# A change to a kernel

A Trainium2 kernel in raw Bass. Each change is traced through the code before it is run; then its result is given, and at the end why.

## The kernel

This version passes the check below. Parts that the changes do not touch are left out, as marked.

~~~python
import numpy as np
import concourse.bass as bass
from concourse import mybir
from contextlib import ExitStack
F32 = mybir.dt.float32
BF16 = mybir.dt.bfloat16
I32 = mybir.dt.int32
ALU = mybir.AluOpType
ACT = mybir.ActivationFunctionType
AX = mybir.AxisListType
P = 128
D = 128
HEADS = 8
DH = D // HEADS
TYPES = 3
CTX = 64
EPS = 1e-5
ALIGN = 4
QUAD = 4
RING = 4
DEEP = 8
UNROLL = 8
BEHIND = 3
PIECE = 5
EARLY = 2
GROUP = 16
NEG = -1e30
PAD_NODE = 1 << 20
class Sizes:
    def __init__(self, nodes, edges):
        self.nodes, self.edges = nodes, edges
        self.blocks = -(-nodes // P)
        self.slots = self.blocks + 1
        self.slots += self.slots % 2
        most = (edges + self.blocks * (P - 1 + ALIGN - 1)) // P
        self.tiles = -(-most // P) * P
        self.live = -(-most // QUAD)
        self.edge_end = -(-edges // ALIGN) * ALIGN
        self.windows = self.edge_end // ALIGN + 1
        self.cols = self.tiles // P
# ... lines 41 to 47 stand in the diff
        rest = self.blocks - 1
        self.turns = 1 + max([-(-most // GROUP)] + [-(-(most * (b + 1) // rest) // GROUP) + rest - b for b in range(rest)])
def wait(eng, sem, value):
    if isinstance(value, int) and value <= 0:
        return
    eng.wait_ge(sem, value)
def build(nc, sz, a):
    NB, NS, T = sz.blocks, sz.slots, sz.tiles
    NQ, PARTS = sz.quads, sz.parts
    LIVE = sz.live
    ctx = ExitStack()
    with ctx:
        def sb(name, shape, dt=F32):
            return ctx.enter_context(nc.sbuf_tensor(name, shape, dt))
        def sem(name):
            return ctx.enter_context(nc.semaphore(name))
        def dram(name, shape, dt=F32):
            return nc.dram_tensor(name, shape, dt, kind="Internal").ap()
# ... lines 66 to 72 stand in the diff
        relt = dram("relt", (T, P), BF16)
        X = sb("X", [P, NS, D])
        H = sb("H", [P, NS, D])
        QTR = sb("QTR", [P, NS * D])
        accw = NS * (D + HEADS + 1)
        fw = sz.span + 2
        ACCR = sb("ACCR", [P, max(NS * 2 * D, accw + 4 * sz.span + (PARTS + 4) * HEADS * (GROUP + 2) + 4)])
        FLG = sb("FLG", [P, max(PARTS * fw // 2, 2 * QUAD * 2 * D + T + 2 * P, 3 * T)])
        MV = sb("MV", [P, RING, QUAD, D])
        G = sb("G", [P, RING * QUAD * 2 * D])
        SCR = sb("SCR", [P, 3072])
        S = sb("S", [P, RING, QUAD, P])
        ST = sb("ST", [P, 2, QUAD, P])
        REL = sb("REL", [P, T])
        SRC = sb("SRC", [P, T], I32)
        BROW = sb("BROW", [1, T], I32)
        W = sb("W", [P, TYPES * 3 * D])
        ROWS = sb("ROWS", [P, 5, D])
        ident = sb("ident", [P, P])
        iota = sb("iota", [P, P])
        MASK = sb("MASK", [P, NS, TYPES])
        ALPHA = sb("ALPHA", [P, NS])
        DEG = sb("DEG", [P, NS])
        OUTDEG = sb("OUTDEG", [P, NS])
# ... lines 97 to 103 stand in the diff
        acc2 = ACCR[:, 0:NS * 2 * D].rearrange("p (b d) -> p b d", d=2 * D)
        acc3 = acc2[:, :, 0:D]
        STATS = ACCR[:, 0:NS * 6].rearrange("p (b k) -> p b k", k=6)
        AT = ACCR[:, accw:accw + 2 * sz.span].rearrange("p (r g e) -> p r g e", r=2, e=P)
        FMAX = ACCR[:, accw + 2 * sz.span:accw + 3 * sz.span]
        FMAX2 = ACCR[:, accw + 3 * sz.span:accw + 4 * sz.span]
        flags = FLG[:, 0:PARTS * fw // 2].bitcast(BF16).rearrange("p (m j) -> p m j", m=PARTS)
        LINES = GROUP + 2
        row0 = accw + 4 * sz.span
        brkw = 2 * PARTS * HEADS * LINES
        BRK = ACCR[0:1, row0:row0 + brkw // 2].bitcast(BF16).rearrange("o (m k x) -> o m k x", m=PARTS, k=2)
        row0 += brkw // 2
        TOP = ACCR[0:1, row0:row0 + 2 * HEADS * LINES].rearrange("o (k x) -> o k x", k=2)
        row0 += 2 * HEADS * LINES
        RUN = ACCR[0:1, row0:row0 + 2 * HEADS * LINES + 4]
        BRKC = OUTDEG[:, NS - 2 * PARTS:NS]
        SROW = FLG[0:1, 2 * QUAD * 2 * D:2 * QUAD * 2 * D + T].bitcast(I32)
        TURNS = FLG[0:1, 2 * QUAD * 2 * D + T:2 * QUAD * 2 * D + T + 2 * P].bitcast(I32)
        RHS = FLG[:, 0:2 * QUAD * 2 * D].rearrange("p (r j d) -> p r j d", r=2, j=QUAD)
        G2 = G[:, :].rearrange("p (r j d) -> p r j d", r=RING, j=QUAD)
        G1 = G[:, :].rearrange("p (r j d) -> p r j d", r=DEEP, j=QUAD)
        PSA = ctx.enter_context(nc.psum_tensor("PSA", [P, 2, QUAD, 2 * D], F32))
        PB = [ctx.enter_context(nc.psum_tensor(f"PB{i}", [P, 512], F32)) for i in range(4)]
        PSQ = PSA[:, :, :, :].rearrange("p r j d -> p (r j d)").rearrange("p (r j d) -> p r j d", r=BEHIND + 1, j=QUAD)
        QD = [PB[1 + r][:, :].rearrange("p (j d) -> p j d", j=QUAD) for r in range(2)]
# ... lines 129 to 135 stand in the diff
        consts = sem("consts")
        def edge_sems(n):
            s = {"onehot_ready": sem(f"onehot_ready_{n}")}
            if n != "scores":
                s |= {k: sem(f"{k}_{n}") for k in ("agg_done", "rows_added")}
            if n != "messages":
                s["gathered"] = [sem(f"gathered{r}_{n}") for r in range(DEEP if n in ("degree", "mean") else RING)]
            return s
        block = ctx.enter_context(nc.Block())
        reg_note = "computed on the chip from the tile's position, always in range"
        def at(i, u, d, ring=RING):
            v = u + d
            i = i + v // UNROLL if v // UNROLL else i
            v %= UNROLL
            return i * UNROLL + v, v % ring, i * (UNROLL // ring) + v // ring, v
        def valid(q):
            return not isinstance(q, int) or 0 <= q < NQ
        def live(q):
            return not isinstance(q, int) or 0 <= q < LIVE
        def position(k):
            m, k = divmod(k, GROUP * sz.chunk)
            g, t = divmod(k, GROUP)
            return m * GROUP * sz.chunk + t * sz.chunk + g
        def gathered_by(q, slot, turn):
            if not isinstance(q, int):
                return (turn + 1) * QUAD * 16
            return 16 * sum(position(k) < LIVE * QUAD for n in range(slot, q + 1, RING) for k in range(n * QUAD, n * QUAD + QUAD))
        def steps(eng, fn, trailing, lead=1):
            for i in range(lead):
                for u in range(UNROLL):
                    fn(i, u)
            if sz.iters > lead + 1:
                with eng.Fori(lead, sz.iters - 1) as i:
                    for u in range(UNROLL):
                        fn(i, u)
            for u in range(UNROLL):
                fn(sz.iters - 1, u)
            for u in range(trailing):
                fn(sz.iters, u)
        LAG = sz.part_iters + 1
        hooks = [m * sz.part_iters + LAG for m in range(PARTS)]
        def layer0_steps(eng, fn, hook=None):
            last = sz.iters + LAG
            at_edge = {0, sz.iters, LAG - 1, LAG, last - 1, last} | set(hooks) | set(range(sz.iters - sz.part_iters, sz.iters))
            i = 0
            while i <= last:
                if i in hooks and hook:
                    hook(hooks.index(i))
                on = (i <= sz.iters, i >= LAG)
                if i in at_edge:
# ... lines 186 to 188 left out
                    continue
# ... lines 190 to 218 left out
        def tiles_by(t, more):
            return min(t * GROUP + more, LIVE * QUAD) if isinstance(t, int) else t * GROUP + more
        def after(d):
            return QUAD * (TURNS_ALL - 1) + 2 + d - NQ
        HIST_STEPS = LIVE // 2
# ... lines 224 to 231 left out
        def early_steps(eng, fn, last):
# ... lines 233 to 243 left out
            with eng.Fori(first, sz.iters - 1) as i:
                for u in range(UNROLL):
                    fn(i, u, False)
            for v in range((sz.iters - 1) * UNROLL, FIRST + 2 * (TURNS_ALL - 1) + last + 1):
                fn(v // UNROLL, v % UNROLL, False)
        def group_of(i, u, d):
            v = u + d
            i = i + v // UNROLL if v // UNROLL else i
            return i * (UNROLL * QUAD // GROUP) + (v % UNROLL) // QUAD
# ... lines 253 to 267 left out
        x_loaded = sem("x_loaded")
        w_loaded = sem("w_loaded")
        counted = sem("counted")
        counted_too = sem("counted_too")
        planned = sem("planned")
        reckoned = sem("reckoned")
        windows_in = sem("windows_in")
        KEYS_KNOWN, WINDOWS_KNOWN, TURNS_KNOWN, SIG_IN, FILM_IN, TILES_MASKED, FILM_KNOWN = range(1, 8)
        TOTALS, ORDER_KNOWN, W_COMBINED, TILES_TURNED = range(1, 5)
        turns_in = sem("turns_in")
        tiles_stored = sem("tiles_stored")
        flags_in = sem("flags_in")
        acc_cleared = sem("acc_cleared")
        pool_added = sem("pool_added")
        reordered = sem("reordered")
        scale_in = sem("scale_in")
        scale_out = sem("scale_out")
        rescaled = sem("rescaled")
        rows_in = sem("rows_in")
        sig_out = sem("sig_out")
        stats_taken = sem("stats_taken")
        factors_known = sem("factors_known")
        normed = sem("normed")
        normed_too = sem("normed_too")
        root_in = sem("root_in")
        root_out = sem("root_out")
        hop_in = sem("hop_in")
        hop_out = sem("hop_out")
        exp_in = sem("exp_in")
        exp_out = sem("exp_out")
        w_free = sem("w_free")
        w_next = sem("w_next")
        hist_in = sem("hist_in")
        table_made = sem("table_made")
        table_out = sem("table_out")
# ... lines 303 to 311 stand in the diff
        DSTI = G[:, 0:TC].bitcast(I32)
        DSTF = G[:, T:T + TC]
        DSTK = G[:, T:2 * T]
        SRCW = G[:, 2 * T:3 * T].bitcast(I32).rearrange("p (c e) -> p c e", c=NC)
        DSTW = G[:, 3 * T:3 * T + NC * (P + 1)].bitcast(I32).rearrange("p (c e) -> p c e", c=NC)
        SRCF = SCR[:, 0:T].rearrange("p (c e) -> p c e", c=NC)
        RELF = SCR[:, T:2 * T].rearrange("p (c e) -> p c e", c=NC)
        JUNK = SCR[:, 2 * T:2 * T + TC]
        JUNKA = G[:, 2 * T:2 * T + TC]
        VAL = SCR[:, 2 * T:3 * T].rearrange("p (c e) -> p c e", c=NC)
        STARTS = SCR[:, 2 * T:2 * T + T // 2].bitcast(BF16).rearrange("p (c e) -> p c e", c=NC)
        DKF = DSTK.rearrange("p (c e) -> p c e", c=NC)
        KEYW = G[:, 0:T].rearrange("p (c e) -> p c e", c=NC)
        RELB = G[:, T:T + T // 2].bitcast(BF16).rearrange("p (c e) -> p c e", c=NC)
        q0 = [0]
        def cut(n, dt=F32):
            v = QTR[:, q0[0]:q0[0] + n]
            q0[0] += n
            return v if dt == F32 else v.bitcast(dt)
        ON_ACT = NS * 3 // 5
        half = NE // 2
        thr_half = cut(NE)
        thr, cnt, bf, b16f, tiles_f, zer, cum, rel0, delta = (cut(NE) for _ in range(9))
        bi = cut(NE, I32)
        ti32 = cut(NE, I32)
        ones = cut(P)
        pI, p15, p4 = (cut(1, I32) for _ in range(3))
        p15f, p4f, tp = (cut(1) for _ in range(3))
        cI = cut(NC, I32)
        grp, tpos, bt, st, off = (cut(NC) for _ in range(5))
        wI = cut(NC, I32)
        bI, sI, kI = (OUTDEG[:, k * NC:(k + 1) * NC].bitcast(I32) for k in range(3))
        prev = cut(NC)
        M = cut(NC * NE).rearrange("p (c b) -> p c b", c=NC)
        MD = cut(NC * NE).rearrange("p (c b) -> p c b", c=NC)
        thrI = cut(NE, I32)
        iotaI = cut(P, I32)
        NTI = cut(NS, I32)
# ... lines 350 to 359 left out
        dueI = cut(NE, I32)
        turn_f = cut(2)
        turnI = OUTDEG[:, 3 * NC:3 * NC + 2].bitcast(I32)
# ... lines 363 to 386 left out
        def pe_proj(pe, n):
            s, (ni, w, cols) = proj[n], proj_w[n]
            pe.wait_ge(s["inputs"], 1)
            def step(b, r):
                if has_block(b):
                    pe.wait_ge(s["placed"], b + 1)
                    wait(pe, s["copied"], b - 1)
                    for t in range(ni):
                        last = nc.tensor.transpose(PB[r][:, t * P:(t + 1) * P], MB[:, r, t, :], ident[:, :])
# ... lines 396 to 484 left out
        MIXED = SCR[:, 4 * D:8 * D].rearrange("p (r d) -> p r d", r=2)
        HC = LIVE * QUAD
        LO = FLG[:, 0:HC // 2].bitcast(BF16)
        HI = FLG[:, HC // 2:HC].bitcast(BF16)
        SRCPM = FLG[:, HC:2 * HC].bitcast(I32)
        SRCTMP = FLG[:, 2 * HC:3 * HC].bitcast(I32)
        RELROW = SCR[:, 0:512].bitcast(BF16).rearrange("p (r e) -> p r e", r=2)
        FAR = SCR[:, 512:1024]
        EA = SCR[:, 1024:3072].rearrange("p (r j e) -> p r j e", r=RING, j=QUAD)
        MEANS = SCR[:, 0:4 * D].rearrange("p (r k d) -> p r k d", r=2, k=2)
        TURNED = SCR[:, 4 * D:8 * D].rearrange("p (r k d) -> p r k d", r=2, k=2)
        YB = SCR[:, 8 * D:10 * D].rearrange("p (r d) -> p r d", r=2)
        eps_col, minus_p = small[:, 14:15], small[:, 15:16]
        TS = MASK[:, :, :].rearrange("p b t -> p (b t)")[:, 0:32].rearrange("p (r k) -> p r k", r=2)
        ATP = PB[3][:, 0:P]
        AEP = PB[3][:, P:2 * P]
        HISTP = PB[2][:, 0:NS]
        def registers(eng, row, q, most):
            _, values = nc.values_load_multi_w_load_instructions(
                row[0:1, bass.ds(q * QUAD, QUAD)], engines=[eng.engine], min_val=0, max_val=most,
                skip_runtime_bounds_check_because=reg_note)
            return values
        def turn_block(eng, t, row=0):
            return nc.values_load(TURNS[0:1, bass.ds(row * P + t, 1)], engines=[eng.engine], min_val=0, max_val=NB if row == 0 else NB - 2,
                                  skip_runtime_bounds_check_because=reg_note)
        def line_of(tab, b):
            return tab[:, bass.ds(b, 1), :].rearrange("p o d -> p (o d)")
        def in_order(k):
            m, k = divmod(k, GROUP * sz.chunk)
            t, g = divmod(k, sz.chunk)
            return m * GROUP * sz.chunk + g * GROUP + t
        def ordered(v):
            return v.rearrange("o (m g t) -> o m t g", m=PARTS, t=GROUP)
        def pool_gathers(pool, n, rows, table):
            s = ps[n]
# ... lines 520 to 525 stand in the diff
                        pool.wait_ge(mv_stored[slot], turn * 16)
                    pool.sem_inc(may_go, 1)
                for j in range(QUAD):
                    k = q * QUAD + j if n == 0 else in_order(q * QUAD + j)
                    if n == 0 and position(k) >= LIVE * QUAD:
                        continue
                    nc.gpsimd.indirect_dma_start(
                        out=rows[:, slot, j, :], out_offset=None, in_=table,
                        in_offset=bass.IndirectOffsetOnAxis(ap=SRC[:, k:k + 1], axis=0),
                    ).then_inc(s["gathered"][slot], 16)
        @block.gpsimd
        def _(pool):
            nc.gpsimd.memset(ident[:, :], 0.0).then_inc(consts, 1)
            pool.wait_ge(consts, 1)
            nc.gpsimd.affine_select(out=ident[:, :], in_=ident[:, :], compare_op=ALU.not_equal, fill=1.0,
                                    base=0, pattern=[[-1, P]], channel_multiplier=1)
            nc.gpsimd.iota(iotaI, pattern=[[1, P]], base=0, channel_multiplier=0)
            nc.gpsimd.iota(thrI, pattern=[[P, NE]], base=0, channel_multiplier=0)
            nc.gpsimd.iota(pI, pattern=[[0, 1]], base=0, channel_multiplier=1)
            nc.gpsimd.iota(cI, pattern=[[8, NC]], base=0, channel_multiplier=0).then_inc(c_ready, 1)
            pool.wait_ge(planned, WINDOWS_KNOWN)
            pool.sem_inc(may_go, 1)
            for c in range(NC):
                for src, dst in ((a["src_win"], SRCW), (a["dst_win"], DSTW)):
                    nc.gpsimd.indirect_dma_start(
                        out=dst[:, c, :], out_offset=None, in_=src,
                        in_offset=bass.IndirectOffsetOnAxis(ap=wI[:, c:c + 1], axis=0)).then_inc(windows_in, 16)
            node, steps_done = [P, NS, D], [0]
            def each(out, x, y, op):
                nc.gpsimd.tensor_tensor(out, x, y, op).then_inc(pool_added, 1)
                steps_done[0] += 1
                pool.wait_ge(pool_added, steps_done[0])
            pool.wait_ge(planned, FILM_KNOWN)
            for b in range(0, NS, PIECE):
                some = slice(b, b + PIECE)
                piece = [P, PIECE, D]
                each(acc1[:, some, :], H[:, some, :], bc(ROWS[:, 3, :], piece, 1), ALU.mult)
# ... lines 563 to 575 stand in the diff
            nc.gpsimd.memset(ACCR[:, :], 0.0).then_inc(acc_cleared, 1)
            for r in range(2):
                pool.wait_ge(proj[0]["stored"][r], 16 * NS // 2)
            pool_gathers(pool, 0, G2, tab2)
            pool.wait_ge(ps[1]["rows_added"], T)
            nc.gpsimd.tensor_copy(SCR[:, 0:T].rearrange("p (m t g) -> p m t g", m=PARTS, t=GROUP), ordered(REL[:, :])).then_inc(reordered, 1)
            pool.wait_ge(reordered, 1)
            nc.gpsimd.tensor_copy(REL[:, :], SCR[:, 0:T]).then_inc(reordered, 1)
            pool.wait_ge(table_out, 16)
            pool_gathers(pool, 2, G1, tab1)
            pool.wait_ge(mixed_out, 16 * TURNS_ALL)
            pool_gathers(pool, 3, G2, tab2)
            pool.wait_ge(rows_stored, 16 * TURNS_ALL)
            pool_gathers(pool, 4, G1, tab1)
        def sp_mixed(sp):
            def store(t, r):
                sp.wait_ge(mixed["staged"], t + 1)
                sp.sem_inc(may_go, 1)
                wait(sp, mixed_out, t * 16)
                sp.sem_inc(may_go, 1)
                b = turn_block(sp, t)
                sp.dma_start(tab2[bass.ds(b * P, P), :], MIXED[:, r, :]).then_inc(mixed_out, 16)
            for r in range(2):
                store(r, r)
            with sp.Fori(1, TURNS_ALL // 2) as k:
                for r in range(2):
                    store(k * 2 + r, r)
            if TURNS_ALL % 2:
                store(TURNS_ALL - 1, 0)
        def sp_edge_rows(sp):
            def step(i, u):
                q, slot, turn, v = at(i, u, 0)
                if live(q):
                    wait(sp, gated["pre_done"], q - RING + 1)
# ... lines 610 to 612 left out
                    sp.dma_start(RELROW[:, v % 2, :], reld.rearrange("(q r) e -> q (r e)", r=QUAD)[bass.ds(q, 1), :]
# ... lines 614 to 646 left out
                if messages and valid(q):
                    sp.wait_ge(mv_stored[slot], (turn + 1) * 16)
                    sp.sem_inc(may_go, 1)
                    wait(sp, weighted["weighted"], q - RING + 1)
                    sp.sem_inc(may_go, 1)
                    sp.dma_start(MV[:, slot, :, :].rearrange("p j d -> p (j d)"),
                                 mvd[bass.ds(q, 1), :, :].rearrange("o p f -> (o p) f")).then_inc(mv_loaded[slot], 16)
                q, slot, turn, _ = at(i, u, 0)
                if scores and valid(q):
                    sp.wait_ge(s["gathered"][slot], gathered_by(q, slot, turn))
                    sp.sem_inc(may_go, 1)
                    sp.dma_start(mvd[bass.ds(q, 1), :, :].rearrange("o p (j d) -> (o p) j d", j=QUAD),
                                 G2[:, slot, :, D:2 * D]).then_inc(mv_stored[slot], 16)
            for q in range(EARLY):
                row(q, q)
            layer0_steps(sp, step)
        def row_bc(v, n):
            return v.rearrange("(o n) -> o n", o=1).to_broadcast([P, n])
        @block.sync
        def _(sp):
            sp.dma_start(DSTI, a["dst_pm"]).then_inc(dst_loaded, 16)
            sp.dma_start(X[:, :, :], a["x"].rearrange("(b p) d -> p b d", p=P)).then_inc(x_loaded, 16)
            loads = [
                (WKT, a["wk_t"].rearrange("t m i -> m t i")), (WVT, a["wv_t"].rearrange("t m i -> m t i")),
                (W3[:, :, 2 * D:3 * D], a["wq"].rearrange("t i o -> i t o")),
                (ATTB, a["att"]), (MSGB, a["msg"]), (FILMW, a["film_w"]),
                (CTXC, a["ctx"].rearrange("(c o) -> c o", o=1)), (NTI, a["ntype"]),
                (SKIP[:, 0:3], row_bc(a["skip"], 3)), (PRI8, row_bc(a["pri"], HEADS)),
                (ROWS[:, 1, :], row_bc(a["ln_g"], D)), (ROWS[:, 2, :], row_bc(a["ln_b"], D)),
                (ROWS[:, 3:5, :].rearrange("p a d -> p (a d)"), row_bc(a["film_b"], 2 * D)),
            ]
            with nc.allow_non_contiguous_dma(reason="columns of a few words"):
                for dst, src in loads:
                    sp.dma_start(dst, src).then_inc(w_loaded, 16)
# ... lines 681 to 691 stand in the diff
                sp.wait_ge(tiles_stored, STORES)
                sp.dma_start(BROW[:, :], metad[0:1, :]).then_inc(rows_in, 16)
            sp_proj(sp, 0)
            sp_layer0(sp)
            sp.wait_ge(w_free, 1)
            sp.dma_start(WA, a["wa"].rearrange("t i o -> i t o")).then_inc(w_next, 16)
            flat = a["src_pm"].rearrange("p t -> (p t)")
            sp.dma_start(SRCPM, flat[0:P * HC].rearrange("(p t) -> p t", p=P)).then_inc(hist_in, 16)
            sp.wait_ge(ps[1]["rows_added"], T)
            with nc.allow_non_contiguous_dma(reason="single words"):
                for m in range(PARTS):
                    run = slice(m * GROUP * sz.chunk, (m + 1) * GROUP * sz.chunk)
                    sp.dma_start(BROW[:, run].rearrange("o (t g) -> o t g", t=GROUP),
                                 metad[0:1, run].rearrange("o (g t) -> o t g", t=GROUP)).then_inc(rows_in, 16)
            sp.dma_start(TURNS, turnd.rearrange("k p -> (k p)").unsqueeze(0)).then_inc(turns_in, 16)
            sp.wait_ge(table_made, 1)
            sp.dma_start(tab1.rearrange("(b p) d -> p b d", p=P), H[:, :, :]).then_inc(table_out, 16)
            sp.dma_start(ROWS[:, 0, :], row_bc(a["b_root"], D)).then_inc(w_next, 16)
            for k, name in enumerate(("w_src", "w_msg", "w_dst", "w_root", "w_edge")):
                sp.dma_start(W[:, k * D:(k + 1) * D], a[name]).then_inc(w_next, 16)
            sp.wait_ge(hist_ready, 1)
            with nc.allow_non_contiguous_dma(reason="single words"):
                for m in range(PARTS):
                    run = slice(m * GROUP * sz.chunk, (m + 1) * GROUP * sz.chunk)
                    sp.dma_start(SROW[:, run].rearrange("o (t g) -> o t g", t=GROUP),
                                 metad[1:2, run].rearrange("o (g t) -> o t g", t=GROUP)).then_inc(srow_in, 16)
            sp.wait_ge(srow_in, 16 * PARTS)
            sp.wait_ge(turns_in, 16)
            sp_mixed(sp)
            sp.wait_ge(mixed_out, 16 * TURNS_ALL)
            for k, name in enumerate(("w_l", "w_r")):
                sp.dma_start(W[:, k * D:(k + 1) * D], a[name]).then_inc(w_next, 16)
            for k, name in enumerate(("b_l", "gamma", "beta")):
                sp.dma_start(ROWS[:, k, :], row_bc(a[name], D)).then_inc(w_next, 16)
# ... lines 726 to 730 left out
        def pe_agg(pe, n, q, slot, par, rhs, width, banks=None, depth=2):
# ... lines 732 to 734 left out
            for j in range(QUAD):
                last = nc.tensor.matmul((PSA if banks is None else banks)[:, par, j, 0:width], S[:, slot, j, :], rhs(j), start=True, stop=True)
            last.then_inc(s["agg_done"], 1)
        def pe_sage(pe, i, u):
            now = turn_at(i, u, 2)
            if now:
# ... lines 741 to 744 left out
                nc.tensor.transpose(PB[1][:, 0:P], MEANS[:, r, 0, :], ident[:, :])
                nc.tensor.transpose(PB[1][:, P:2 * P], MEANS[:, r, 1, :], ident[:, :]).then_inc(sage["sage_turned"], 1)
# ... lines 747 to 766 left out
        def pe_degree(pe):
            s, t_ = ps[2], mixed
            def step(i, u, hist):
                q, slot, turn, v = at(i, u, 0)
                now = early_turn(i, u, 3, hist)
                if now:
# ... lines 773 to 775 left out
                    nc.tensor.transpose(PB[1][:, r * P:(r + 1) * P], HN[:, r, :], ident[:, :]).then_inc(t_["turned"], 1)
                now = early_turn(i, u, 4, hist)
                if now:
# ... lines 779 to 783 left out
                    nc.tensor.matmul(own, ident[:, :], HN[:, r, :], start=False, stop=False, skip_group_check=True)
                    nc.tensor.matmul(own, ident[:, :], ROWS[:, 0, :], start=False, stop=True, skip_group_check=True
# ... lines 786 to 803 left out
        def _(pe):
# ... lines 805 to 817 left out
            for c in range(NC):
                for k, f in enumerate((RELF, SRCF)):
                    last = nc.tensor.transpose(PB[2 * k + c // 4][:, (c % 4) * P:(c % 4 + 1) * P], f[:, c, :], ident[:, :])
# ... lines 821 to 826 left out
            def hop(*products):
                hops[0] += 1
                pe.wait_ge(hop_in, hops[0])
                for lhs, rhs, dst in products:
                    last = nc.tensor.matmul(dst, lhs, rhs, start=True, stop=True)
                last.then_inc(hop_out, 1)
            def carries(m):
                pe.wait_ge(s["grp_copied"], min((m + 1) * sz.chunk + 1, sz.groups))
                wait(pe, w["grp_copied"], m * sz.chunk)
                hop((FMAX[:, sz.span - 1:sz.span], ident[:, :], ENDS[:, 0:P]), (FMAX2[:, 0:1], ident[:, :], ENDS[:, P:2 * P]))
                hop((CLINE(2), small[0:1, 3:4], CARRIES[:, 0:1]), (CLINE(3), small[0:1, 3:4], CARRIES[:, 1:2]))
                pe.wait_ge(exp_in, m + 1)
            def step(i, u, scores, messages):
                q, slot, turn, v = at(i, u, -1)
                if scores and valid(q):
                    pe.wait_ge(s["st_made"], q + 1)
                    wait(pe, s["multiplied"], q - 1)
                    blocks = registers(pe, BROW, q, NB)
                    for j in range(QUAD):
                        last = nc.tensor.matmul(QD[v % 2][:, j, :], ST[:, v % 2, j, :],
                                                QT[:, bass.ds(blocks[j], 1), :].rearrange("p o d -> p (o d)"), start=True, stop=True)
                    last.then_inc(s["q_spread"], 1)
                q, slot, turn, v = at(i, u, -3)
                if scores and valid(q) and v % 4 == 3:
                    pe.wait_ge(s["reduced"], q + 1)
                    g = group_of(i, u, -3)
                    wait(pe, s["grp_copied"], g)
                    if messages:
                        wait(pe, w["grp_copied"], (i - LAG) * 2 + (1 if u == 2 else 2))
                    nc.tensor.transpose(ATP, ABUF[:, (v // 4) % 2, :], ident[:, :]).then_inc(s["grp_turned"], 1)
                q, slot, turn, v = at(i - LAG, u, 0)
                if isinstance(i, int) and i in hooks[1:] and u == 4:
                    pe.wait_ge(rescaled, hooks.index(i))
                if messages and valid(q) and v % 4 == 0:
                    g = group_of(i - LAG, u, 0)
                    pe.wait_ge(w["grp_staged"], g + 1)
                    wait(pe, w["grp_copied"], g)
                    if scores and not (isinstance(i, int) and i == sz.iters and u):
                        wait(pe, s["grp_copied"], i * 2 - 1 + (u > 0))
                    else:
                        wait(pe, s["grp_copied"], sz.groups)
                    nc.tensor.transpose(AEP, ATS[:, (v // 4) % 2, :], ident[:, :]).then_inc(w["grp_turned"], 1)
                q, slot, turn, v = at(i - LAG, u, -3)
                if messages and valid(q):
                    pe.wait_ge(w["weighted"], q + 1)
                    pe_agg(pe, 1, q, 2 + v % 2, v % 2, lambda j: WM[:, v % 2, j, :], WMW)
                if isinstance(i, int) and i in hooks[1:] and u == 3:
                    pe.wait_ge(w["grp_copied"], hooks.index(i) * sz.chunk + 1)
# ... lines 875 to 881 stand in the diff
            pe.wait_ge(mixed["settled"], TURNS_ALL)
            pe.wait_ge(rows_in, 16 * (1 + PARTS))
            s = gated
            def step(i, u):
                q, slot, turn, v = at(i, u, 0)
                if live(q):
                    blocks = registers(pe, BROW, q, NB)
                    pe.wait_ge(ea_loaded[slot], (turn + 1) * 64)
                    wait(pe, s["gate_done"], 2 * (q - 1))
                    for j in range(QUAD):
                        nc.tensor.matmul(QD[v % 2][:, j, :], EA[:, slot, j, :], W[:, 4 * D:5 * D], start=j == 0, stop=False,
                                         skip_group_check=True)
                    pe.wait_ge(s["st_made"], q + 1)
                    for j in range(QUAD):
                        nc.tensor.matmul(QD[v % 2][:, j, :], ST[:, v % 2, j, :],
                                         QT[:, bass.ds(blocks[j], 1), :].rearrange("p o d -> p (o d)"), start=False, stop=False,
                                         skip_group_check=True)
                    pe.wait_ge(ps[3]["gathered"][slot], (turn + 1) * 64)
                    nc.tensor.matmul(QD[v % 2], ident[:, :], G2[:, slot, :, 0:D], start=False, stop=True,
                                     skip_group_check=True).then_inc(s["pre_done"], 1)
                q, slot, turn, v = at(i, u, -1)
                if live(q):
                    pe.wait_ge(s["multiplied"], q + 1)
                    pe_agg(pe, 3, q, slot, v % 2, lambda j: RHS[:, v % 2, j, :], 2 * D)
            steps(pe, step, 1)
            pe.wait_ge(w_next, 16 * 12)
            pe_plain(pe, 4)
        @block.scalar
        def _(act):
            turn_no = [0]
            roots = [0]
            def root(t):
                roots[0] += 1
                act.wait_ge(root_in, roots[0])
# ... lines 916 to 987 left out
            def ring_group(g):
                flat = AT.rearrange("p r g e -> p (r g e)")
                return flat[:, bass.ds((g % (2 * sz.chunk)) * P, P)]
# ... lines 991 to 1089 left out
        def plain(dve, n, onehot, row_adder, more=None, trailing=BEHIND):
# ... lines 1091 to 1103 left out
            dve.wait_ge(ps[n]["rows_added"], LIVE * QUAD)
        def degree(dve, onehot, row_adder, stats, factors, out_known):
# ... lines 1106 to 1159 left out
            dve.wait_ge(ps[2]["rows_added"], LIVE * QUAD)
        @block.vector
        def _(dve):
# ... lines 1163 to 1172 left out
            def row_adder(n, acc, width, q, par, on=True, banks=PSA):
# ... lines 1174 to 1177 left out
                def add(j):
                    rows = acc[:, bass.ds(blocks[j], 1), :].rearrange("p o d -> p (o d)")
# ... lines 1180 to 1182 left out
                    v_.tensor_tensor(rows, rows, banks[:, par, j, 0:width], ALU.add).then_inc(s["rows_added"], 1)
# ... lines 1184 to 1266 left out
            c(v_.tensor_tensor(DIAG, KEYS, bc(ident[:, 0:NB], [P, 3, NB], 1), ALU.mult))
# ... lines 1268 to 1286 left out
            c(v_.tensor_scalar(p15, pI, GROUP - 1, None, ALU.bitwise_and))
# ... lines 1288 to 1292 left out
            c(v_.tensor_scalar(tp, p15f, float(sz.chunk), None, ALU.mult))
            c(v_.tensor_scalar(tpos, grp, tp, None, ALU.add))
            for m in range(1, PARTS):
                c(v_.tensor_scalar(off, grp, float(m * sz.chunk), float((GROUP - 1) * sz.chunk), ALU.is_ge, ALU.mult))
# ... lines 1297 to 1309 left out
            c(v_.tensor_scalar(when[:, 0:NB], cum[:, 1:NE], float(GROUP - 1), None, ALU.add))
# ... lines 1311 to 1356 left out
            c(v_.tensor_copy(RELB, RELF))
            c(v_.tensor_copy(prev.unsqueeze(2), DSTW[:, :, 0:1]))
            c(v_.tensor_tensor(STARTS[:, :, 1:P], KEYW[:, :, 1:P], KEYW[:, :, 0:P - 1], ALU.not_equal))
            c(v_.tensor_tensor(STARTS[:, :, 0:1], KEYW[:, :, 0:1], prev.unsqueeze(2), ALU.not_equal))
            c(v_.tensor_scalar(STARTS, STARTS, NEG, None, ALU.mult))
            c(v_.tensor_copy(kI.unsqueeze(2), KEYW[:, :, P - 1:P]))
            c(v_.memset(flags[:, :, sz.span:sz.span + 1], NEG))
            dve.sem_inc(planned, 1)
            dve.wait_ge(reckoned, TILES_TURNED)
            for k, dst in enumerate((REL, SRC)):
                for h in range(-(-NC // 4)):
                    n = min(4, NC - 4 * h) * P
                    c(v_.tensor_copy(dst[:, 4 * h * P:4 * h * P + n], PB[2 * k + h][:, 0:n]))
            c(v_.tensor_tensor(ROWS[:, 1, :], ROWS[:, 1, :], ROWS[:, 3, :], ALU.mult))
            c(v_.tensor_tensor(ROWS[:, 2, :], ROWS[:, 2, :], ROWS[:, 3, :], ALU.mult))
            c(v_.tensor_tensor(ROWS[:, 2, :], ROWS[:, 2, :], ROWS[:, 4, :], ALU.add))
            dve.sem_inc(planned, 1)
            dve_proj(dve, 0)
            dve.wait_ge(tiles_stored, STORES)
            c(v_.tensor_copy(IOTAP, iota[:, :]))
            c(v_.tensor_tensor(MASK[:, :, :], MASK[:, :, :], ALPHA[:, :].unsqueeze(2).to_broadcast([P, NS, TYPES]), ALU.mult))
            c(v_.tensor_scalar(ALPHA[:, :], ALPHA[:, :], -1.0, 1.0, ALU.mult, ALU.add))
            s, w = scored, weighted
            c(v_.memset(WM[:, :, :, D + HEADS:D + HEADS + 1], 1.0))
            hops = [0]
            def hop():
                dve.sem_inc(hop_in, 1)
                hops[0] += 1
                dve.wait_ge(hop_out, hops[0])
            carry = CLINE(4)[:, 0:HEADS].unsqueeze(2)
            shift = CLINE(4)[:, 16:16 + HEADS]
            lines = lambda row: row.rearrange("o (h t) -> o h t", h=HEADS)
            top = [TOP[:, k, :] for k in range(2)]
            run = [RUN[:, k * HEADS * LINES:(k + 1) * HEADS * LINES] for k in range(2)]
            c(v_.memset(CLINE(4), 2 * NEG))
            dve.wait_ge(acc_cleared, 1)
            c(v_.memset(TOP, 2 * NEG))
            c(v_.memset(BRK, 2 * NEG))
            def breaks(u):
                if u == 0:
                    dve.wait_ge(flags_in, 16 * flag_dmas)
                for m in range(u, PARTS, UNROLL - 1):
# ... lines 1399 to 1407 stand in the diff
                at_m = AT[:, m % 2, :, :].rearrange("p g e -> p (g e)")
                ahead, behind = flags[:, m, 0:sz.span], flags[:, m, 1:sz.span + 1]
                c(v_.tensor_tensor_scan(FMAX, ahead, at_m, 2 * NEG, ALU.add, ALU.max))
                c(v_.tensor_tensor_scan(FMAX2[:, ::-1], behind[:, ::-1], at_m[:, ::-1], 2 * NEG, ALU.add, ALU.max))
                hop()
                c(v_.tensor_copy(TOP.rearrange("o k (h t) -> o k h t", h=HEADS)[:, :, :, 1:GROUP + 1],
                                 ENDS.rearrange("o (k t h) -> o k h t", k=2, h=HEADS)))
                c(v_.tensor_copy(lines(top[0])[:, :, 0:1], carry))
                c(v_.tensor_tensor_scan(run[0], BRK[:, m, 0, :], top[0], 4 * NEG, ALU.add, ALU.max))
                c(v_.tensor_tensor_scan(run[1][:, ::-1], BRK[:, m, 1, ::-1], top[1][:, ::-1], 4 * NEG, ALU.add, ALU.max))
                for k in range(2):
                    c(v_.tensor_copy(CLINE(2 + k).rearrange("o (t h) -> o h t", h=HEADS), lines(run[k])[:, :, 2 * k:2 * k + GROUP]))
                dve.sem_inc(hop_in, 1)
                hops[0] += 1
                if m:
                    c(v_.tensor_tensor(shift.unsqueeze(2), carry, lines(run[1])[:, :, 1:2], ALU.max))
                    c(v_.tensor_tensor(shift.unsqueeze(2), carry, shift.unsqueeze(2), ALU.subtract))
                    c(v_.tensor_scalar(CLINE(4)[:, 32:33], flags[0:1, m, 0:1], -1.0, None, ALU.is_ge))
                    c(v_.tensor_scalar(shift, shift, CLINE(4)[:, 32:33], None, ALU.mult))
                    dve.sem_inc(scale_in, 1)
                c(v_.tensor_copy(carry, lines(run[0])[:, :, GROUP:GROUP + 1]))
                dve.wait_ge(hop_out, hops[0])
                c(v_.tensor_copy(small[:, 1:3], CARRIES))
                c(v_.tensor_tensor_scan(FMAX, ahead, at_m, small[:, 1:2], ALU.add, ALU.max))
                fb, bb = FMAX[:, ::-1], behind[:, ::-1]
                c(v_.tensor_tensor_scan(fb, bb, fb, small[:, 2:3], ALU.add, ALU.max))
                c(v_.tensor_tensor(FMAX, at_m, FMAX, ALU.subtract))
                dve.sem_inc(exp_in, 1)
            def rescale(m):
                k = m * sz.chunk * GROUP - 1
                block_col = BROW[0:1, k:k + 1]
                c(v_.tensor_copy(CLINE(4)[:, 33:34], block_col))
                c(v_.tensor_copy(CLINE(4)[:, 35:36], LASTK[0:1, m:m + 1]))
                c(v_.scalar_tensor_tensor(CLINE(4)[:, 34:35], CLINE(4)[:, 33:34], -float(P), CLINE(4)[:, 35:36], ALU.mult, ALU.add))
# ... lines 1442 to 1444 left out
                hop()
# ... lines 1446 to 1452 left out
            def step(i, u, scores, messages):
# ... lines 1454 to 1487 left out
                if isinstance(i, int) and i in hooks[1:] and u == 3:
                    dve.wait_ge(ps[1]["rows_added"], hooks.index(i) * sz.chunk * GROUP)
# ... lines 1490 to 1495 left out
            dve.wait_ge(ps[1]["rows_added"], T)
# ... lines 1497 to 1522 left out
            dve.wait_ge(rows_in, 16 * (1 + PARTS))
# ... lines 1524 to 1589 left out
            dve.wait_ge(ps[3]["rows_added"], LIVE * QUAD)
# ... lines 1591 to 1628 left out
def kernel(x, src, dst, edge_attr_128, node_type_3, **w):
# ... lines 1630 to 1633 left out
    sz = Sizes(x.shape[0], src.shape[0])
    rows = sz.slots * P
# ... lines 1636 to 1640 left out
    def windows(v, value, before=0):
# ... lines 1642 to 1648 left out
    arrays = {
        "x": padded(x, rows, 0),
# ... lines 1651 to 1653 left out
        "ea_t": cont(padded(ea, sz.edge_end + P, 0).T),
        "ntype": cont(padded(ntype, rows, 0).reshape(sz.slots, P).T),
# ... lines 1656 to 1673 left out
~~~

## The check

Each version is built for the chip and then run in the instruction-level simulator with its race detector on. The run must end, and the outputs must be finite and agree with the reference within bounds. A version can fail by a data race, a semaphore race, a deadlock, NaN or inf, wrong values, a read of memory that it has not written, or a refusal by the build. The simulator fills memory that was never written with NaN and refuses most reads of bytes that still belong to an earlier tile.

## Change 1, to the kernel above

~~~diff
--- before.py
+++ after.py
@@ -41,7 +41,7 @@
         self.quads = self.tiles // QUAD
         self.groups = self.tiles // GROUP
         self.iters = self.quads // UNROLL
-        self.parts = max(p for p in range(1, 8) if self.iters % p == 0)
+        self.parts = max(p for p in range(1, 15) if self.iters % p == 0)
         self.chunk = self.groups // self.parts
         self.span = self.chunk * P
         self.part_iters = self.iters // self.parts
@@ -66,7 +66,7 @@
         tab2 = dram("tab2", (NS * P, 2 * D))
         tab1 = dram("tab1", (NS * P, D))
         mvd = dram("mvd", (NQ, P, QUAD * D))
-        flagd = dram("flagd", (T, P), BF16)
+        flagd = dram("flagd", (GROUP, T // GROUP, P), BF16)
         metad = dram("metad", (3, T), I32)
         turnd = dram("turnd", (2, P), I32)
         reld = dram("reld", (T, P), BF16)
@@ -97,7 +97,7 @@
         st1 = sb("st1", [P, NS])
         st2 = sb("st2", [P, NS])
         small = sb("small", [P, 16])
-        LASTK = sb("LASTK", [1, 8], I32)
+        LASTK = sb("LASTK", [1, 16], I32)
         QT = QTR[:, 0:NS * D].rearrange("p (b d) -> p b d", d=D)
         acc0 = ACCR[:, 0:accw].rearrange("p (b d) -> p b d", d=D + HEADS + 1)
         acc1 = ACCR[:, 0:NS * D].rearrange("p (b d) -> p b d", d=D)
@@ -129,7 +129,7 @@
         HOP = PB[3][:, 3 * P:4 * P]
         ENDS = PB[3][0:1, 2 * P:4 * P]
         CARRIES = PB[3][:, 3 * P:3 * P + 2]
-        BREAKS = PSA[:, :, :, :].rearrange("p r j d -> p (r j d)")[0:1, 0:2 * PARTS * P]
+        BREAKS = PSA[:, :, :, :].rearrange("p r j d -> p (r j d)")[0:1, 0:PARTS * P]
         IOTAP = PB[0][:, 0:P]
         GATEP = PB[3][:, :].rearrange("p (j d) -> p j d", j=QUAD)
         dve_done = sem("dve_done")
@@ -303,9 +303,10 @@
         srow_in = sem("srow_in")
         out_stored = sem("out_stored")
         NE = NB + 1
+        ROWS_OF, PER_COL = P // GROUP, P // GROUP // sz.chunk
         SHIFT = ALIGN.bit_length() - 1
-        STORES = 16 * (6 + sz.chunk)
-        flag_dmas = HEADS * (PARTS + 1) + 1
+        STORES = 16 * (5 + 2 * ROWS_OF)
+        flag_dmas = HEADS * 2 + 1
         NC = sz.cols
         WK = 3 * D
         TC = -(-sz.edges // P)
@@ -520,6 +521,8 @@
             ring = len(s["gathered"])
             for q in range(NQ if n == 0 else LIVE):
                 slot, turn = q % ring, q // ring
+                if n == 0 and all(position(k) >= LIVE * QUAD for k in range(q * QUAD, q * QUAD + QUAD)):
+                    continue
                 if turn:
                     pool.wait_ge(rows_read[n], q - ring + 1)
                     if n == 0:
@@ -563,13 +566,11 @@
                 each(acc1[:, some, :], acc1[:, some, :], bc(ROWS[:, 2, :], piece, 1), ALU.add)
                 each(X[:, some, :], X[:, some, :], acc1[:, some, :], ALU.add)
             pool.wait_ge(tiles_stored, STORES)
-            starts = flagd.rearrange("(m g t) e -> t m g e", m=PARTS, t=GROUP)
+            starts = flagd.rearrange("t g e -> t (g e)").rearrange("t (m j) -> t m j", m=PARTS)
             with nc.allow_non_contiguous_dma(reason="single flags"):
                 for h in range(HEADS):
-                    for m in range(PARTS):
-                        nc.gpsimd.dma_start(flags[h:P:HEADS, m, 0:sz.span].rearrange("t (g e) -> t g e", e=P),
-                                            starts[:, m]).then_inc(flags_in, 16)
-                    nc.gpsimd.dma_start(flags[h:P - HEADS:HEADS, :, sz.span:sz.span + 1], starts[1:GROUP, :, 0, 0:1]).then_inc(flags_in, 16)
+                    nc.gpsimd.dma_start(flags[h:P:HEADS, :, 0:sz.span], starts).then_inc(flags_in, 16)
+                    nc.gpsimd.dma_start(flags[h:P - HEADS:HEADS, :, sz.span:sz.span + 1], starts[1:GROUP, :, 0:1]).then_inc(flags_in, 16)
                 run = sz.chunk * GROUP
                 if PARTS > 1:
                     nc.gpsimd.dma_start(LASTK[0:1, 1:PARTS], metad[2:3, run - 1:(PARTS - 1) * run:run]).then_inc(flags_in, 16)
@@ -681,11 +682,12 @@
                 sp.wait_ge(planned, TURNS_KNOWN)
                 sp.dma_start(turnd.rearrange("k p -> p k"), turnI).then_inc(tiles_stored, 16)
                 sp.wait_ge(planned, TILES_MASKED)
-                sp.dma_start(flagd.rearrange("(c p) e -> p c e", p=P), STARTS).then_inc(tiles_stored, 16)
                 sp.dma_start(relt.rearrange("(c p) e -> p c e", p=P), RELB).then_inc(tiles_stored, 16)
-                for g in range(sz.chunk):
-                    sp.dma_start(reld.rearrange("(m t g) e -> g t m e", m=PARTS, t=GROUP)[g],
-                                 RELB[g * GROUP:(g + 1) * GROUP, :, :]).then_inc(tiles_stored, 16)
+                for k in range(ROWS_OF):
+                    rows = slice(k * GROUP, (k + 1) * GROUP)
+                    sp.dma_start(flagd.rearrange("t (c k) e -> k t c e", k=ROWS_OF)[k], STARTS[rows, :, :]).then_inc(tiles_stored, 16)
+                    sp.dma_start(reld.rearrange("(c h t g) e -> h g t c e", h=PER_COL, t=GROUP, g=sz.chunk)[k // sz.chunk, k % sz.chunk],
+                                 RELB[rows, :, :]).then_inc(tiles_stored, 16)
                 sp.dma_start(metad[2, :].rearrange("(c p) -> p c", p=P), kI).then_inc(tiles_stored, 16)
                 sp.dma_start(metad[0, :].rearrange("(c p) -> p c", p=P), bI).then_inc(tiles_stored, 16)
                 sp.dma_start(metad[1, :].rearrange("(c p) -> p c", p=P), sI).then_inc(tiles_stored, 16)
@@ -875,7 +877,8 @@
                     pe.wait_ge(s["grp_copied"], min(i * 2, sz.groups))
                     hop((CLINE(5), CLINE(4)[:, 24:24 + HEADS], HOP[:, 0:HEADS]))
                 if isinstance(i, int) and i == LAG - 1 and u == UNROLL - 1:
-                    hop(*((BRKC[:, k:k + 1], ident[:, :], BREAKS[:, k * P:(k + 1) * P]) for k in range(2 * PARTS)))
+                    for n in range(2):
+                        hop(*((BRKC[:, n * PARTS + k:n * PARTS + k + 1], ident[:, :], BREAKS[:, k * P:(k + 1) * P]) for k in range(PARTS)))
             layer0_steps(pe, step, carries)
             pe_proj(pe, 1)
             pe_degree(pe)
@@ -1399,9 +1402,10 @@
                     for k in range(2):
                         c(v_.tensor_reduce(BRKC[:, 2 * m + k:2 * m + k + 1], flags[:, m, k:sz.span + k], AX.X, ALU.min))
                 if u == UNROLL - 1:
-                    hop()
-                    c(v_.tensor_copy(BRK.rearrange("o m k (h t) -> o (m k) h t", h=HEADS)[:, :, :, 1:GROUP + 1],
-                                     BREAKS.rearrange("o (x t h) -> o x h t", t=GROUP, h=HEADS)))
+                    for n in range(2):
+                        hop()
+                        c(v_.tensor_copy(BRK.rearrange("o m k (h t) -> o (m k) h t", h=HEADS)[:, n * PARTS:(n + 1) * PARTS, :, 1:GROUP + 1],
+                                         BREAKS.rearrange("o (x t h) -> o x h t", t=GROUP, h=HEADS)))
             def maxima(m):
                 dve.wait_ge(s["grp_copied"], (m + 1) * sz.chunk)
                 wait(dve, exp_out, m)
~~~

### Trace

1. Hunks in order.
- `parts` is now the largest divisor of `iters` up to 14. This sets PARTS, `chunk`, `span`, `part_iters`, LAG and the hooks.
- `flagd` becomes (GROUP, T // GROUP, P).
- LASTK grows to 16 words.
- BREAKS becomes PARTS*P columns of PSA.
- ROWS_OF and PER_COL are new; STORES and `flag_dmas` are recounted.
- `pool_gathers` skips a quad whose four tiles are all past the live ones.
- Flags load with two DMAs per head.
- SP stores STARTS and RELB in 8 row groups.
- PE and DVE each split the breaks hop in two.

2. Sizes. `iters` is 4*NC. G holds 4096 words, and DSTW ends at 3T + 129*NC. NC=8 would end at 4104, so NC is at most 7. For NC=7: T=896, NQ=224, iters=28, groups=56. PARTS goes from 7 to 14, chunk from 8 to 4, span from 1024 to 512, part_iters from 4 to 2, LAG from 5 to 3. PER_COL is 2. NC=5 and NC=6 also give chunk 4 and part_iters 2.

3. Space. The BREAKS end is 14*128 = 1792 of PSA's 2048 words. Each 128-word result stays in one 2 KiB bank. Flags need 14*514/2 = 3598 words, and FLG has at least 4096+896+256. The BRK, TOP and RUN tail needs 18*144+4 words, exactly the ACCR term. LASTK is written at 1:14. BRKC takes the last 28 columns of OUTDEG and may overlap the `bI`, `sI`, `kI` columns. Those are read by SP stores, and DVE runs `dve.wait_ge(tiles_stored, STORES)` before BRKC exists. NS itself is not printed.

4. Does the new flag layout name the same tiles? Partition p of column c is p = 64h + 16g + t. Row group k = 4h + g writes `flagd[t, 8c + k]`. With m = 2c + h this is group 4m + g. The load splits t's row into m and 512 elements, giving the same m, g, e. The extra column takes `starts[1:GROUP, :, 0:1]`, the first flag of line t+1, shape [15, 14, 1] on both sides. The layout agrees.

5. `reld` row: c*128 + h*64 + t*4 + g equals `position` for m = 2c + h. Indices k//4 and k%4 select h and g. Both sides are [16, 7, 128]. The data is right.

6. Counts. The stores are turnd, relt, 16 row-group stores and three metad stores: 21, against 5 + 2*8 = 21. The flag DMAs are 16, plus one for LASTK: 17, against HEADS*2+1. The LASTK source slice 63:832:64 has 13 elements, as does 1:14. All increments of each total are awaited together.

7. Breaks. DVE's `range(u, PARTS, 7)` gives m=u and u+7 for u=0..6. At u=7 it gives m=7 again, a harmless rewrite completed by `c` before the hop. PE and DVE each do two hops. Hop n covers columns n*14 to n*14+13, and DVE copies (m k) rows n*14 onward. PE's second batch waits for `hop_in`, raised only after the first copy has completed, so BREAKS is not overwritten while read. At i=LAG-1 no message aggregation has started in PSA.

8. Does the shorter lag hold? At hook m, i=2m+3. Score groups turned in iterations 0..2m+2 number 1+2(2m+2) = 4m+5. `carries` asks for min(4(m+1)+1, 56). For m=0 this is 5 of 5, for m=6 it is 29 of 29, and for m=13 it is capped at 56. The message groups then done are 4m, as `wait(pe, w["grp_copied"], m * sz.chunk)` asks. At u=3, `min(i * 2, sz.groups)` is 2i, capped at 56 for i=29, and that many have also been turned. The AT ring has 8 groups. Group 4m is consumed from i=2m+3 and its slot is refilled from i=2m+4, u=6; the ACT lines that do this are left out. No cycle appears here.

9. Does the gather count hold for dead tiles? For an integer q, `gathered_by` counts only positions below LIVE*QUAD. For a loop variable it returns `(turn + 1) * QUAD * 16`, which assumes that all four gathers of every quad were issued. Dead tiles are never gathered, so a quad with a dead tile must run with integer i. `at_edge` supplies that through `range(sz.iters - sz.part_iters, sz.iters)`.

10. Before the change this range was 24..27, the whole last 128 tiles. T is rounded up to 128, so it held every dead tile. Now it is 26..27, only the last 64 tiles. The other edges are 0, 2, 3, 28, 30, 31 and the odd hooks 3..29. Iteration 25 is a hook; iteration 24 is in no set.

11. Iteration 24 by hand: q=192..199 starts part 12, base 768. Quad 195 has g=0, t=12..15, positions 816, 820, 824, 828. If the live count is for example 824, the last two are skipped. Slot 3 then receives 49*64 - 32 increments through turn 48, while SP's wait, if iteration 24 runs with a loop variable, asks for 49*64. Pool's next gather into slot 3, q=199, first waits `mv_stored[3]` >= 49*16, which SP raises only after its own wait. That is a cycle. The Trainium skill's DMA page says that a DMA adds 16 on completion, so no other increment fills the gap.

12. Conditions. The cycle needs a live count of at most 828, in the lower part of the last 128 tiles; node and edge counts are not printed. For NC=5 or 6 the same iteration, iters-4, falls out of the edges. It also needs non-edge iterations to run with a loop variable; lines 190 to 218 are left out. The type tests in `gathered_by` and `valid` allow for such iterations. Formerly every dynamic stretch was three iterations; now each stretch outside `at_edge` is one.

13. Does the new `continue` itself lose a wait? A skipped quad writes nothing. The next live quad in that slot waits `rows_read` for q-3 and `mv_stored` for its turn, which cover the skipped quad's readers. SP's integer count for skipped quads matches the gathers issued. This closes.

14. Weighing. Layout, counts, hops and space agree. What stays open is the static range that shrank with `part_iters` while dead tiles can still span 128. If the sizes put dead tiles in the next-to-last part and iteration 24 runs with a loop variable, SP and Pool wait on each other on every schedule. The forecast is a hang, moderated by the unprinted sizes and loop lines. If it passes, the riskiest access is that same gathered wait, closed by the live count or static emission.

Verdict before the run: it deadlocks (chance of passing: 47 in 100).

### Result

The version passed the check. It also gave the right result on a Trainium2 chip.

## Why change 1 passed

A near version failed with a semaphore race:

~~~text
SemaphoreRace: SP (I-15070) increments semaphore 204:mv_stored3 from 832 to 848 and is not ordered after Pool (I-3342)'s wait for it >= 832, which can be met by SP (I-15026) (incremented it to 832) and also by this update: on hardware the wait may pass after either.
~~~

From that version to this one:

~~~diff
--- before.py
+++ after.py
@@ -522,4 +522,6 @@
             for q in range(NQ if n == 0 else LIVE):
                 slot, turn = q % ring, q // ring
+                if n == 0 and all(position(k) >= LIVE * QUAD for k in range(q * QUAD, q * QUAD + QUAD)):
+                    continue
                 if turn:
                     pool.wait_ge(rows_read[n], q - ring + 1)
~~~

The risky place is a quad whose four tiles are all dead. With 14 parts, quad 211 has k = 844..847, positions 880, 884, 888 and 892.

In the near version Pool still ran `pool.wait_ge(mv_stored[slot], turn * 16)` for such a quad. Slot 3, turn 52 gives 832, the message's value. Every gather was then skipped, so `gathered_by` on SP asked for nothing new. SP's 53rd store into the slot could raise `mv_stored3` from 832 to 848 with nothing ordering it after Pool's wait or after the increment to 832. Reading the pair as quad 211 follows from these counts; the message names only instructions and values. The rule is that a wait must not be satisfiable by a later increment that is ordered neither after the wait nor after the increments that the wait counted.

The added `if n == 0 and all(position(k) >= LIVE * QUAD ...)` with `continue` removes the wait together with the gathers. For a live quad, at least one gather follows Pool's wait and SP's store waits for it, which orders the increment.

The seven-part kernel has no such guard. Its worst quad, 223, starts at position 871, so one live tile per quad protected it if `LIVE * QUAD` is at least 872. All dead tiles then lie in part 13, past 832, in iterations 26 and 27, still covered by `range(sz.iters - sz.part_iters, sz.iters)`.

The trace in hindsight. The forecast was wrong. Step 11 took a live count of 824 "for example", and steps 12 and 14 rested the hang on a count of at most 828. That count was never tested against the kernel that passes.

There, without the `continue`, part 6 starts at 768 and quad 195 covers positions 864, 872, 880 and 888. At 824 all four are dead, which leaves Pool's wait with no gather behind it: the same unordered pattern as the near version. Requiring a live tile in every quad up to 223 gives a count of at least 872, so quad 195 is wholly live after the change and the cycle cannot form.

Step 13 asked whether the skip loses a wait, but not why the skip is there. Its case of a later live quad in the slot does not arise either: from 211 on, slot 3 holds 215, 219 and 223, whose first positions are 881, 882 and 883, dead as well if 211 is dead. The trace's counts for stores, flag DMAs and hops stand. Step 3 misstates the size of FLG: `2 * QUAD * 2 * D` is 2048, so that term is 2048+896+256 = 3200 words, and FLG is sized by `PARTS * fw // 2`, exactly the 3598 words that the flags need; they still fit. Step 12 is also inexact: with seven parts the dynamic stretches 22..23 and 30..31 were two iterations, not three.

To carry over. When a change re-partitions tiles and skips dead ones, first bound the live count from what the passing kernel needs. Then check that each slot wait kept for a skipped quad still precedes something its signaller waits for, or that the signaller's later increment is ordered after those the wait counted.
